# A change to a kernel

A Trainium2 kernel in raw Bass. Each change is traced through the code before it is run; then its result is given, and at the end why.

## The inputs

From the reference program:

~~~python
kernel_name = 'mk_decoder_postln_d2_seqx_r4_9c7732'
~~~

The reference program's inputs, by name, type and shape:

~~~text
x: float32 [16, 256, 256]
ctx_1024: float32 [16, 256, 256]
L0_attn_w_qkv: float32 [256, 768]
L0_attn_w_proj: float32 [256, 256]
L0_attn_b_proj: float32 [256]
L0_xattn_Wi_w: float32 [8, 768]
L0_xattn_Wi_b: float32 [8]
L0_xattn_Wf_w: float32 [8, 768]
L0_xattn_Wf_b: float32 [8]
L0_xattn_gn_w: float32 [256]
L0_xattn_gn_b: float32 [256]
L0_ffn_w_gate: float32 [1024, 256]
L0_ffn_w_up: float32 [1024, 256]
L0_ffn_w_down: float32 [256, 1024]
L1_attn_w_qkv: float32 [256, 768]
L1_attn_w_proj: float32 [256, 256]
L1_attn_b_proj: float32 [256]
L1_xattn_wq_w: float32 [256, 256]
L1_xattn_wq_b: float32 [256]
L1_xattn_wk_w: float32 [256, 256]
L1_xattn_wk_b: float32 [256]
L1_xattn_wv_w: float32 [256, 256]
L1_xattn_wv_b: float32 [256]
L1_xattn_proj_w: float32 [256, 256]
L1_xattn_proj_b: float32 [256]
L1_ffn_W1: float32 [256, 1024]
L1_ffn_b1: float32 [1024]
L1_ffn_W2: float32 [1024, 256]
L1_ffn_b2: float32 [256]
~~~

## The kernel

This version passes the check below. Parts that the changes do not touch are left out, as marked.

~~~python
from contextlib import ExitStack
import numpy as np
import concourse.bass as bass
from concourse import mybir
F32 = mybir.dt.float32
F16 = mybir.dt.float16
BF16 = mybir.dt.bfloat16
ALU = mybir.AluOpType
ACT = mybir.ActivationFunctionType
AX = mybir.AxisListType
P = 128
LANES = 2
BATCH, TOK, DIM = 16, 256, 256
TT = TOK // P
KT = DIM // P
HEADS, HD = 16, 16
MH, MHD = 8, 32
INTER = 1024
IT = INTER // P
PAIRS = HEADS // 2
SLOT = 32
LOOPS = BATCH // LANES
RING = 3
PBUF = 4
MAGIC = 1.5 * 2.0 ** 23
# ... lines 26 to 42 stand in the diff
        for u in range(PAIRS):
            add("exp", a, u)
            if u in (3, 5):
# ... lines 46 to 51 stand in the diff
    add("ctx")
    attention(0)
    add("xT", 1)
    add("gates")
# ... lines 56 to 65 left out
        add("gateup", 0, t)
    for t in range(TT):
        add("hT", 0, t)
    add("down")
# ... lines 70 to 78 stand in the diff
def merged(sides):
    out, ready, at, tensor = [], [0.0] * len(sides), [0] * len(sides), 0.0
    while any(at[i] < len(side) for i, side in enumerate(sides)):
# ... lines 82 to 88 stand in the diff
def side(lane, steps, shift):
    return [(name, lane, occ, unit, shift) for name, occ, unit in steps]
FIRST, SECOND = BATCH_STEPS[:SPLIT], BATCH_STEPS[SPLIT:]
PASSES = LOOPS - 1
REGIONS = [
    (False, 0, side(1, FIRST, 0)),
# ... lines 95 to 116 stand in the diff
    ang = np.arange(TOK, dtype=np.float32)[:, None] * inv[None, :]
    row = np.arange(P) % HD
    cos = np.cos(ang).astype(np.float32).T[row % (HD // 2)]
    sin = np.sin(ang).astype(np.float32).T[row % (HD // 2)] * np.where(row < HD // 2, -1, 1)[:, None].astype(np.float32)
    future = np.where(np.arange(P)[:, None] > np.arange(P)[None, :], np.float32(NEG), np.float32(0))
    sel = np.zeros((P, MH, P), np.float32)
    for part in range(3):
# ... lines 124 to 129 left out
C_ID, C_COS, C_SIN, C_FUT, C_SEL = 0, P, P + TOK, P + 2 * TOK, 2 * P + 2 * TOK
C_ONE = C_SEL + MH * P
C_ALL = C_ONE + TOK
def decoder_kernel(nc, x, ctx, consts, w_qkv0, w_proj0, w_gates, b_gates, w_gate, w_up, w_down,
# ... lines 134 to 136 left out
    with es:
# ... lines 138 to 143 left out
        def lane_sem(name):
            return [sem(f"{name}{i}") for i in range(LANES)]
        W_qkv = [sb("W_qkv0", [P, KT, 3 * DIM]), sb("W_qkv1", [P, KT, 3 * DIM])]
        W_swap = sb("W_swap", [P, KT, 2 * DIM])
        W_x = sb("W_x", [P, 3, KT, DIM])
# ... lines 149 to 154 left out
        W_2 = sb("W_2", [P, IT, DIM])
        col_b = sb("col_b", [P, 2 * KT + IT])
        row_b = sb("row_b", [P, 7, DIM])
        cst = sb("cst", [P, C_FUT])
        ident = cst[:, C_ID:C_ID + P]
        cos = cst[:, C_COS:C_COS + TOK]
        sin = cst[:, C_SIN:C_SIN + TOK]
# ... lines 162 to 172 left out
        XB = lanes("XB", [P, TT, DIM])
        YO = lanes("YO", [P, 2, TT, DIM])
        Y = [v[:, 0] for v in YO]
# ... lines 176 to 178 left out
        XT_ = lanes("XT", [P, KT, TOK])
        CT = lanes("CT", [P, KT, TOK])
        parts = lanes("parts", [P, 2, 2, KT, TOK], F16)
        QS = lanes("QS", [P, HEADS, TOK], F16)
        KS = lanes("KS", [P, PAIRS, TOK], F16)
        VA = lanes("VA", [P, TT, HEADS, SLOT])
        VM = lanes("VM", [P, TT, MH, 64])
        PB = lanes("PB", [P, PBUF, 4 * TOK])
# ... lines 187 to 207 left out
        part_dram = [nc.dram_tensor(f"part_dram{i}", [2, 2, KT, P, TOK], F16, kind="Internal").ap() for i in range(LANES)]
        ctx_dram = [nc.dram_tensor(f"ctx_dram{i}", [2, KT, P, TOK], F16, kind="Internal").ap() for i in range(LANES)]
        xm_dram = [nc.dram_tensor(f"xm_dram{i}", [2, KT, P, TOK], F16, kind="Internal").ap() for i in range(LANES)]
        ring = [es.enter_context(nc.psum_tensor(f"ring{i}", [P, 1024], F32)) for i in range(RING)]
# ... lines 212 to 215 left out
        set_pe = sem("set_pe")
        ring_full = [sem(f"ring_full{i}") for i in range(RING)]
        x_loaded, c_loaded, stored = lane_sem("x_loaded"), lane_sem("c_loaded"), lane_sem("stored")
        xt_ready, ct_ready = lane_sem("xt_ready"), lane_sem("ct_ready")
# ... lines 220 to 227 stand in the diff
        o_ready, ot_ready = lane_sem("o_ready"), lane_sem("ot_ready")
        y_ready, stats, moments = lane_sem("y_ready"), lane_sem("stats"), lane_sem("moments")
        eps_added, rstd_ready, x_ready = lane_sem("eps_added"), lane_sem("rstd_ready"), lane_sem("x_ready")
        g_dve, g_copy, g_abs, g_exp, g_log, m3_ready, gt_ready = (
            lane_sem(n) for n in ("g_dve", "g_copy", "g_abs", "g_exp", "g_log", "m3_ready", "gt_ready"))
        at_ready, eneg_ready, d_ready, c_ready = (lane_sem(n) for n in ("at_ready", "eneg_ready", "d_ready", "c_ready"))
        n_dve, n_sq, n_eps, n_rstd = (lane_sem(n) for n in ("n_dve", "n_sq", "n_eps", "n_rstd"))
        q_dve, xq_ready, xqt_ready = lane_sem("q_dve"), lane_sem("xq_ready"), lane_sem("xqt_ready")
        relu_done, square_done, h_dve, h_mul, hq_ready, hqt_ready = (
            lane_sem(n) for n in ("relu_done", "square_done", "h_dve", "h_mul", "hq_ready", "hqt_ready"))
        h1_ready = lane_sem("h1_ready")
        def flat(lane, at, n):
            return PB[lane][:, :, :].rearrange("p b n -> p (b n)")[:, at:at + n]
        G = [flat(L, 0, 8 * TOK)[0:MH].rearrange("p (n t) -> p n t", n=8) for L in range(LANES)]
        KM = [flat(L, 3072, 1024).bitcast(F16).rearrange("p (h t) -> p h t", h=MH) for L in range(LANES)]
        XQ = [o.rearrange("p t d -> p (t d)")[:, 0:256].bitcast(BF16).rearrange("p (t d) -> p t d", t=TT) for o in O]
# ... lines 244 to 251 stand in the diff
            return flat(lane, 2048 * t, INTER)
        def hid_r(lane, t):
            return flat(lane, 2048 * t + 1024, INTER)
# ... lines 255 to 267 stand in the diff
                "heads": [[(o_ready[L], ATTN, occ + 1)]],
                "oT": [[(ot_ready[L], ATTN, occ + 1)]],
                "proj": [[(y_ready[L], NORMS * TT, (NORM_OF[min(occ, 2)] + 1) * TT)]],
                "gates": [[(g_copy[L], 2, 2)], [(eneg_ready[L], 1, 1)]],
                "decay": [[(d_ready[L], 2 * MH, 4 * unit + 4)]],
                "mix": [[(c_ready[L], MH // 2, unit + 1)]],
                "mixnorm": [[(n_dve[L], N_STEPS, 5)]],
                "quant": [[(xqt_ready[L], 1, 1)]],
# ... lines 276 to 283 stand in the diff
                self.looped, self.first, self.before = looped, first, before
                self.steps, self.used = numbered(steps)
                self.reads = []
                for name, L, occ, unit, shift, _ in self.steps:
                    self.reads += [[(*r, shift) for r in reads] for reads in reads_of(name, L, occ, unit)]
                assert len(self.reads) == self.used
            def uses(self, bank):
                return len(range(bank, self.used, RING))
# ... lines 292 to 294 left out
        regions, before = [], [0] * RING
# ... lines 296 to 316 left out
        def _(sp):
# ... lines 318 to 333 left out
            with nc.allow_non_contiguous_dma(reason="columns of biases, once"):
                for dst, src in loads:
                    sp.dma_start(dst, src).then_inc(loaded, 16)
            sp.wait_ge(loaded, 16 * N_LOAD)
            sp.wait_ge(set_pool, N_POOL)
            sp.wait_ge(set_dve, N_DVE)
            for L in range(LANES):
                sp.sem_inc(stored[L], 16)
            for it, name, L, occ, unit, n, place in walk(sp):
                if name == "ctx":
                    sp.wait_ge(stored[L], it * 16 + 16)
# ... lines 345 to 349 left out
                    sp.wait_ge(ctx_hi[L], it + 1)
                    sp.dma_start(ctx_dram[L][0].rearrange("k p t -> p k t"), parts[L][:, 0, 1]).then_inc(ctx_out[L], 16)
                    sp.wait_ge(ctx_lo[L], it + 1)
                    sp.dma_start(ctx_dram[L][1].rearrange("k p t -> p k t"), parts[L][:, 1, 1]).then_inc(ctx_out[L], 16)
                if name == "xT" and occ == 1:
                    sp.wait_ge(xm_hi[L], it + 1)
                    sp.wait_ge(ctx_out[L], it * 32 + 32)
                    for slot, part in enumerate((0, 1, 0, 1)):
                        src = ctx_dram[L][part].rearrange("k p t -> (k p) t").rearrange("(h r) t -> r h t", r=MHD)
                        sp.dma_start(KM[L][SLOT * slot:SLOT * slot + SLOT, :, :], src).then_inc(ctx_stacked[L], 16)
                    sp.dma_start(xm_dram[L][0].rearrange("k p t -> p k t"), parts[L][:, 0, 0]).then_inc(xm_out[L], 16)
                    sp.wait_ge(xm_lo[L], it + 1)
                    sp.dma_start(xm_dram[L][1].rearrange("k p t -> p k t"), parts[L][:, 1, 0]).then_inc(xm_out[L], 16)
                    sp.wait_ge(xm_out[L], it * 32 + 32)
# ... lines 364 to 392 stand in the diff
                      .then_inc(stored[L], 16)
            for L in range(LANES):
                sp.wait_ge(stored[L], 16 * LOOPS + 16)
        @block.tensor
        def _(pe):
            def claim(place, n):
                region, at = place
                if n >= RING:
                    read(region, at, n - RING)
                return ring[n % RING]
            def read(region, at, n):
                for done, per_batch, count, shift in region.reads[n]:
                    pe.wait_ge(done, (at + shift if shift else at) * per_batch + count)
# ... lines 406 to 408 left out
            def filled(ins, n):
                ins.then_inc(ring_full[n % RING], 1)
# ... lines 411 to 415 left out
            def rows_out(bank, at, w, c0, xt):
                for m in range(KT):
                    for k in range(KT):
                        ins = pe.matmul(bank[:, at + m * TOK:at + (m + 1) * TOK], w[:, k, c0 + m * P:c0 + (m + 1) * P],
                                        xt[:, k, :], start=(k == 0), stop=(k == KT - 1))
                return ins
            def tokens_out(bank, xt, w, n=KT):
                for t in range(TT):
                    for k in range(n):
                        ins = pe.matmul(bank[:, t * DIM:(t + 1) * DIM], xt(k)[:, t * P:(t + 1) * P], w[:, k],
                                        start=(k == 0), stop=(k == n - 1))
                return ins
# ... lines 428 to 432 left out
            for it, name, L, occ, unit, n, place in walk(pe, end_of_pass):
                if name == "ctx":
                    b = claim(place, n)
                    pe.wait_ge(c_loaded[L], it * 16 + 16)
                    filled(turn_x(C[L], b), n)
                elif name == "xT":
                    b = claim(place, n)
                    if occ == 0:
                        pe.wait_ge(x_loaded[L], it * 16 + 16)
# ... lines 442 to 472 stand in the diff
                                            QS[L][0:96, 2 * unit + j, t * P:(t + 1) * P], KS[L][0:96, unit, :],
                                            start=True, stop=True)
                    filled(ins, n)
                elif name == "negmax":
                    b = claim(place, n)[:, :].bitcast(F16)
                    pe.wait_ge(nm_hi[L], it * ATTN + occ + 1)
                    pe.wait_ge(nm_lo[L], it * ATTN + occ + 1)
# ... lines 480 to 483 left out
                elif name == "exp":
                    b = claim(place, n)
                    if unit == 0:
                        pe.wait_ge(nm_row[L], (it * ATTN + occ) * 32 + 32)
# ... lines 488 to 493 left out
                elif name == "pv":
                    pe.wait_ge(exp_done[L], (it * ATTN + occ) * PAIRS + 2 * unit + 2)
                    if unit == 0:
                        pe.wait_ge(v_ready[L], it * ATTN + occ + 1)
                    if unit:
                        pe.wait_ge(u_ready[L], it * ACC_USES + ACC_AT[occ] + unit)
                    for t in range(TT):
                        for j in range(4):
                            src = PB[L][:, (2 * unit + j // 2) % PBUF, :]
                            at = (j % 2) * 512 + t * TOK
# ... lines 504 to 506 left out
                    ins.then_inc(pv_done[L], 1)
                elif name == "heads" or name == "mixnorm":
                    b = claim(place, n)
                    pe.wait_ge(u_ready[L], it * ACC_USES + (ACC_AT[occ] if name == "heads" else ACC_MIX) + 4)
# ... lines 511 to 515 left out
                elif name == "oT":
                    b = claim(place, n)
                    pe.wait_ge(o_ready[L], it * ATTN + occ + 1)
                    filled(turn_x(O[L], b), n)
                elif name == "proj":
                    b = claim(place, n)
                    pe.wait_ge(ot_ready[L], it * ATTN + occ + 1)
                    filled(tokens_out(b, lambda k: OT[L][:, k, :], W_o[:, occ]), n)
                elif name == "gates":
                    b = claim(place, n)
                    pe.wait_ge(xt_ready[L], it * XT + 2)
                    pe.wait_ge(ct_ready[L], it + 1)
                    pe.matmul(b[0:40, 0:TOK], b_g[:, :], ones[0:1, :], start=True, stop=False)
                    for k in range(6):
                        src = XT_[L][:, k, :] if k < KT else CT[L][:, k % KT, :]
# ... lines 531 to 537 left out
                elif name == "decay":
# ... lines 539 to 541 left out
                    for j in range(2):
                        h, at = 2 * unit + j, 512 * j
# ... lines 544 to 548 left out
                elif name == "mix":
# ... lines 550 to 553 left out
                    for j in range(2):
                        h, at = 2 * unit + j, 512 * j
# ... lines 556 to 559 left out
                elif name == "mixv":
                    pe.wait_ge(c_ready[L], it * 4 + unit + 1)
                    pe.wait_ge(vm_ready[L], it + 1)
                    pe.wait_ge(u_ready[L], it * ACC_USES + ACC_MIX + unit)
# ... lines 564 to 569 left out
                    ins.then_inc(pv_done[L], 1)
# ... lines 571 to 587 left out
                elif name == "hT":
                    b = claim(place, n)[:, :].bitcast(BF16)
                    pe.wait_ge(hq_ready[L], it * TT + unit + 1)
                    for i in range(IT):
                        ins = pe.transpose(b[:, i * P:(i + 1) * P], HQ[L][:, unit, i * P:(i + 1) * P], identb[:, :])
                    filled(ins, n)
                elif name == "down":
                    b = claim(place, n)
                    pe.wait_ge(hqt_ready[L], it * TT + TT)
                    filled(tokens_out(b, lambda k: HQT[L][:, k, :], W_dn, IT), n)
# ... lines 598 to 613 stand in the diff
                region, at = place
                act.wait_ge(ring_full[n % RING], region.fills(n, at))
                return ring[n % RING]
            act.wait_ge(set_pool, N_POOL)
            act.wait_ge(set_dve, N_DVE)
            for it, name, L, occ, unit, n, place in walk(act):
                if name == "ctx":
# ... lines 621 to 625 left out
                    act.activation(VM[L][:, :, :, 0:MHD].rearrange("p t h d -> p (t h) d"),
                                   C[L][:, :, :].rearrange("p t (h d) -> p (t h) d", d=MHD), ACT.Copy)\
                       .then_inc(vm_ready[L], 1)
                elif name == "xT":
                    b = full(place, n)
                    if occ == 1:
                        act.activation(parts[L][:, 0, 0].rearrange("p k t -> p (k t)"), b[:, 0:512], ACT.Copy)\
# ... lines 633 to 658 stand in the diff
                elif name == "exp":
                    b = full(place, n)
                    if unit >= PBUF:
                        act.wait_ge(pv_done[L], it * ACC_USES + ACC_AT[occ] + (unit - PBUF) // 2 + 1)
                    act.activation(PB[L][:, unit % PBUF, :], b[:, :], ACT.Exp, scale=HD ** -0.5)\
                       .then_inc(exp_done[L], 1)
                elif name in ("pv", "mixv"):
                    k = (ACC_AT[occ] if name == "pv" else ACC_MIX) + unit
                    act.wait_ge(pv_done[L], it * ACC_USES + k + 1)
# ... lines 668 to 673 left out
                elif name == "gates":
                    b = full(place, n)
                    act.activation(G[L][:, 0, :], b[32:40, 0:TOK], ACT.Copy).then_inc(g_copy[L], 1)
                    act.activation(G[L][:, 5, :], b[0:8, 0:TOK], ACT.Copy).then_inc(g_copy[L], 1)
# ... lines 678 to 682 left out
                    act.activation(G[L][:, 3, :], G[L][:, 2, :], ACT.Ln, bias=1.0).then_inc(g_log[L], 1)
# ... lines 684 to 687 left out
                elif name == "decay":
                    b = full(place, n)
                    act.wait_ge(at_ready[L], it + 1)
                    for j in range(2):
# ... lines 692 to 695 left out
                        act.activation(D[:, TOK:], b[:, 512 * j + TOK:512 * j + 384], ACT.Exp,
                                       bias=aT[L][:, 1, h:h + 1]).then_inc(d_ready[L], 1)
# ... lines 698 to 706 left out
                elif name == "hT":
                    b = full(place, n)[:, :].bitcast(BF16)
                    act.activation(HQT[L][:, :, unit * P:(unit + 1) * P],
                                   b[:, 0:1024].rearrange("p (i t) -> p i t", t=P), ACT.Copy)\
# ... lines 711 to 718 stand in the diff
        def _(dve):
            def full(place, n):
                region, at = place
                dve.wait_ge(ring_full[n % RING], region.fills(n, at))
                return ring[n % RING]
# ... lines 724 to 738 left out
            qk = W_qkv[0][:, :, 0:2 * DIM].rearrange("p k (h two r) -> p k h two r", two=2, r=HD // 2)
# ... lines 740 to 762 left out
            def layer_norm(it, L, norm):
                k = it * NORMS + norm
                for t in range(TT):
                    dve.wait_ge(y_ready[L], k * TT + t + 1)
                    dve.bn_stats(st[L][:, t], Y[L][:, t]).then_inc(stats[L], 1)
                dve.wait_ge(stats[L], k * TT + TT)
                dve.tensor_copy(spare[:, 0:1], st[L][:, 0, 0:1])
                for t in range(TT):
                    dve.bn_aggr(mv[L][:, t], st[L][:, t]).then_inc(moments[L], 1)
                dve.wait_ge(moments[L], k * TT + TT)
                dve.tensor_scalar(ve[L][:, :], mv[L][:, :, 1], EPS, None, ALU.add).then_inc(eps_added[L], 1)
                dve.wait_ge(rstd_ready[L], k + 1)
                for t in range(TT):
                    dve.tensor_scalar(X[L][:, t], Y[L][:, t], mv[L][:, t, 0:1], rstd[L][:, t:t + 1],
                                      ALU.subtract, ALU.mult).then_inc(x_ready[L], 1)
            def flat2(a):
                return a.rearrange("p a b -> p (a b)")
            for it, name, L, occ, unit, n, place in walk(dve):
                if name == "ctx":
                    dve.wait_ge(ctx_hi[L], it + 1)
                    dve.wait_ge(ct_ready[L], it + 1)
                    dve.tensor_tensor(flat2(parts[L][:, 1, 1]), flat2(CT[L][:, :, :]), flat2(parts[L][:, 0, 1]), ALU.subtract)\
                       .then_inc(ctx_lo[L], 1)
                elif name == "xT" and occ == 1:
                    dve.wait_ge(xm_hi[L], it + 1)
# ... lines 788 to 823 stand in the diff
                                      b[:, :].rearrange("p (a k) -> p a k", a=4), AX.X, ALU.max, negate=True)\
                       .then_inc(max_done[L], 1)
                elif name == "negmax":
                    k = it * ATTN + occ
                    src = nm[L][:, :, :].rearrange("p h t -> p t h")
                    dve.wait_ge(max_done[L], k * PAIRS + PAIRS)
                    dve.tensor_copy(nm2[L][:, :, 0, :], src).then_inc(nm_hi[L], 1)
                    dve.wait_ge(nm_hi[L], k + 1)
                    dve.tensor_tensor(nm2[L][:, :, 1, :], src, nm2[L][:, :, 0, :], ALU.subtract).then_inc(nm_lo[L], 1)
                elif name == "heads":
                    b = full(place, n)[:, :].rearrange("p (h c) -> p h c", c=SLOT)
                    sums = rs[L][:, :, :].rearrange("p t h -> p (t h)")
                    k = it * ATTN + occ
                    dve.reciprocal(sums, b[:, :, HD]).then_inc(rs_ready[L], 1)
                    dve.wait_ge(rs_ready[L], k + 1)
# ... lines 839 to 851 stand in the diff
                    def step(ins):
                        ins.then_inc(g_dve[L], 1)
                    dve.wait_ge(g_copy[L], it * 2 + 2)
                    dve.wait_ge(g_log[L], it + 1)
                    step(dve.scalar_tensor_tensor(out=Gl[:, 4, :], in0=Gl[:, 0, :], scalar=0.0, in1=Gl[:, 3, :],
                                                  op0=ALU.min, op1=ALU.subtract))
# ... lines 858 to 860 left out
                    dve.tensor_tensor(GT[L][0:MH, :], Gl[:, 5, :], Gl[:, 6, :], ALU.subtract).then_inc(gt_ready[L], 1)
# ... lines 862 to 878 left out
                elif name == "mix":
# ... lines 880 to 882 left out
                    dve.scalar_tensor_tensor(out=D, in0=b[:, :].rearrange("p (j n) -> p j n", j=2)[:, :, 0:384],
                                             scalar=MHD ** -0.5,
                                             in1=D,
                                             op0=ALU.mult, op1=ALU.mult).then_inc(c_ready[L], 1)
                elif name == "mixnorm":
                    b = full(place, n)[:, :].rearrange("p (h c) -> p h c", c=64)
                    k = it * N_STEPS
                    heads = TT * MH
# ... lines 891 to 925 left out
                    dve.wait_ge(xb_ready[L], it * 5 + 2)
                    dve.tensor_tensor(flat2(Y[L]), flat2(Y[L]), flat2(XB[L][:, :, :]), ALU.add)\
                       .then_inc(y_ready[L], TT)
                    layer_norm(it, L, 1)
                elif name == "quant":
# ... lines 931 to 934 left out
                    dve.wait_ge(x_ready[L], (it * NORMS + 2) * TT)
# ... lines 936 to 945 left out
                    for t in range(TT):
                        dve.wait_ge(q_dve[L], k + 5 + t)
                        dve.tensor_scalar(XQ[L][:, t], Y[L][:, t], MAGIC, None, ALU.subtract).then_inc(xq_ready[L], 1)
# ... lines 949 to 955 left out
                elif name == "gateup":
# ... lines 957 to 963 left out
                    dve.tensor_tensor(H, hid_r(L, t), b[:, :], ALU.mult).then_inc(h_mul[L], 1)
# ... lines 965 to 981 left out
                    dve.tensor_scalar(HQ[L][:, t], H, MAGIC, None, ALU.subtract).then_inc(hq_ready[L], 1)
                elif name == "down":
                    b = full(place, n)
                    dve.wait_ge(h_dve[L], it * TT * H_STEPS + TT * H_STEPS)
                    for t in range(TT):
                        dve.scalar_tensor_tensor(out=Y[L][:, t], in0=b[:, t * DIM:(t + 1) * DIM], scalar=h_s[L][:, t, 5:6],
                                                 in1=X[L][:, t], op0=ALU.mult, op1=ALU.add).then_inc(y_ready[L], 1)
                    layer_norm(it, L, 2)
        @block.gpsimd
        def _(pool):
# ... lines 992 to 996 left out
            for L in range(LANES):
# ... lines 998 to 1000 left out
                setup(pool.memset(VA[L][:, :, :, :], 0.0))
                setup(pool.memset(VM[L][:, :, :, :], 0.0))
            pool.wait_ge(set_pool, 3 + 5 * LANES)
            for L in range(LANES):
                setup(pool.memset(VA[L][:, :, :, HD:HD + 1], 1.0))
                setup(pool.memset(VM[L][:, :, :, MHD:MHD + 1], 1.0))
# ... lines 1007 to 1013 stand in the diff
                    pool.wait_ge(x_loaded[L], it * 16 + 16)
                pool.tensor_tensor(XB[L][:, :, :], X[L][:, :, :], row_b[:, bias:bias + 1, :].to_broadcast([P, TT, DIM]),
                                   ALU.add).then_inc(xb_ready[L], 1)
            def inverse_root(it, L, norm):
                k = it * NORMS + norm
# ... lines 1019 to 1035 stand in the diff
                    pool.tensor_tensor(vr[L][:, :], vr[L][:, :], half[:, 0:TT * MH], ALU.pow).then_inc(n_rstd[L], 1)
                    inverse_root(it, L, 1)
def kernel(**inputs):
    import numpy as _np
# ... lines 1040 to 1045 left out
    gates = _np.zeros((3 * DIM, 40), a["L0_xattn_Wi_w"].dtype)
# ... lines 1047 to 1069 left out
~~~

## The check

Each version is built for the chip and then run in the instruction-level simulator with its race detector on. The run must end, and the outputs must be finite and agree with the reference within bounds. A version can fail by a data race, a semaphore race, a deadlock, NaN or inf, wrong values, a read of memory that it has not written, or a refusal by the build. The simulator fills memory that was never written with NaN and refuses most reads of bytes that still belong to an earlier tile.

## Change 1, to the kernel above

~~~diff
--- before.py
+++ after.py
@@ -26,17 +26,23 @@
 EPS = 1e-5
 NEG = -1e30
 ATTN, XT, NORMS = 3, 5, 6
-COST = {"ctx": (0.9, 3), "xT": (0.9, 2.0), "qkv": (6, 14), "max": (0.5, 1.1), "negmax": (0.2, 6), "exp": (0.5, 1.0),
+COST = {"ctx": (0.9, 3), "xT": (0.9, 2.0), "qk0": (3.5, 3.5), "qk": (1.8, 1.8), "v": (1.8, 7), "max": (0.5, 1.1), "negmax": (0.2, 6), "exp": (0.5, 1.0),
         "pv": (1.1, 1.1), "heads": (1, 3), "oT": (0.5, 1.6), "proj": (1.8, 5.5), "gates": (3, 10), "decay": (0.5, 1),
         "mix": (0.4, 1.3), "mixv": (1, 1.3), "mixnorm": (1, 13), "quant": (0.3, 1.5), "gateup": (2, 5), "hT": (0.7, 1.6),
-        "down": (1.8, 5.5), "up1": (3.5, 4), "down1": (3.5, 8)}
+        "down": (1.8, 5.5), "up1": (1.8, 1.8), "down1": (1.8, 1.8)}
 def lane_steps():
     out = []
     def add(name, occ=0, unit=0):
         out.append((name, occ, unit))
     def attention(a):
-        add("xT", (0, 2, 3)[a])
-        add("qkv", a)
+        if a < 2:
+            add("xT", (0, 2)[a])
+            add("qk", a, 0)
+            add("qk", a, 1)
+            add("v", a)
+        else:
+            add("xT", 3)
+            add("qk", a, 0)
         for u in range(PAIRS):
             add("max", a, u)
         add("negmax", a)
@@ -46,6 +52,9 @@
                 add("pv", a, (u - 3) // 2)
         add("pv", a, 2)
         add("pv", a, 3)
+        if a == 1:
+            add("qk", 2, 1)
+            add("v", 2)
         add("heads", a)
         add("oT", a)
         add("proj", a)
@@ -70,9 +79,10 @@
     attention(1)
     attention(2)
     add("xT", 4)
-    add("up1", 0, 0)
-    add("up1", 0, 1)
-    add("down1")
+    for u in range(4):
+        add("up1", 0, u)
+    for t in range(TT):
+        add("down1", 0, t)
     return out
 BATCH_STEPS = lane_steps()
 SPLIT = BATCH_STEPS.index(("xT", 2, 0))
@@ -82,7 +92,8 @@
         i = min((max(ready[i], tensor), ready[i], i) for i, side in enumerate(sides) if at[i] < len(side))[-1]
         name, lane, occ, unit, shift = sides[i][at[i]]
         start = max(ready[i], tensor)
-        tensor, ready[i] = start + COST[name][0], start + COST[name][1]
+        held, until = COST["qk0" if (name, occ) == ("qk", 0) else name]
+        tensor, ready[i] = start + held, start + until
         out.append(sides[i][at[i]])
         at[i] += 1
     return out
@@ -95,22 +106,20 @@
     (True, 0, merged([side(0, BATCH_STEPS, 0), side(1, SECOND, 0) + side(1, FIRST, 1)])),
     (False, PASSES, merged([side(0, BATCH_STEPS, 0), side(1, SECOND, 0)])),
 ]
-RING_USES = {"ctx": 1, "xT": 1, "max": 1, "negmax": 1, "exp": 1, "heads": 1, "oT": 1, "proj": 1, "gates": 2,
+RING_USES = {"qk": 1, "v": 1, "ctx": 1, "xT": 1, "max": 1, "negmax": 1, "exp": 1, "heads": 1, "oT": 1, "proj": 1, "gates": 2,
              "decay": 1, "mix": 1, "mixnorm": 1, "quant": 1, "gateup": 2, "hT": 1, "down": 1, "up1": 1, "down1": 1}
-def ring_uses(name, occ):
-    return (3, 2, 2)[occ] if name == "qkv" else RING_USES.get(name, 0)
 def numbered(steps):
     out, used = [], 0
     for step in steps:
         out.append((*step, used))
-        used += ring_uses(step[0], step[2])
+        used += RING_USES.get(step[0], 0)
     return out, used
 NORM_OF = (0, 3, 4)
 ACC_AT, ACC_MIX, ACC_USES = (0, 8, 12), 4, 16
 G_STEPS, N_STEPS, Q_STEPS, H_STEPS = 6, 13, 9, 7
 N_POOL = 3 + 7 * LANES
 N_DVE = 3 + 4 + 2 * PAIRS + 2 * KT + 13
-HI_STEPS = 4
+HI_STEPS = 2
 def shape_constants():
     ident = np.eye(P, dtype=np.float32)
     inv = (1.0 / np.float32(10000.0) ** (np.arange(0, HD, 2, dtype=np.float32) / np.float32(HD))).astype(np.float32)
@@ -220,8 +229,9 @@
         ctx_hi, ctx_lo, ctx_out, ctx_stacked = (lane_sem(n) for n in ("ctx_hi", "ctx_lo", "ctx_out", "ctx_stacked"))
         xm_hi, xm_lo, xm_out, xm_stacked = (lane_sem(n) for n in ("xm_hi", "xm_lo", "xm_out", "xm_stacked"))
         vm_ready, xb_ready = lane_sem("vm_ready"), lane_sem("xb_ready")
-        rot_a, rot_b, rot = lane_sem("rot_a"), lane_sem("rot_b"), lane_sem("rot")
-        hi_ready, lo_ready, part_out, stacked = (lane_sem(n) for n in ("hi_ready", "lo_ready", "part_out", "stacked"))
+        rot_parts, rot = lane_sem("rot_parts"), lane_sem("rot")
+        hi_ready, lo_ready, part_out, stacked = (
+            [lane_sem(f"{n}_{j}") for j in "qk"] for n in ("hi_ready", "lo_ready", "part_out", "stacked"))
         v_ready, max_done, nm_hi, nm_lo = (lane_sem(n) for n in ("v_ready", "max_done", "nm_hi", "nm_lo"))
         nmT_ready, nm_row = lane_sem("nmT_ready"), lane_sem("nm_row")
         exp_done, pv_done, u_ready, rs_ready = (lane_sem(n) for n in ("exp_done", "pv_done", "u_ready", "rs_ready"))
@@ -244,8 +254,8 @@
         XQT = [v[:, 0].bitcast(BF16).rearrange("p (k t) -> p k t", k=KT) for v in XT_]
         HQ = [flat(L, 0, 4096).rearrange("p (t n) -> p t n", t=TT)[:, :, 1024:1536].bitcast(BF16) for L in range(LANES)]
         HQT = [v[:, :, :].rearrange("p g t -> p (g t)").bitcast(BF16).rearrange("p (i t) -> p i t", i=IT) for v in U]
-        def rot_t(lane, n):
-            return flat(lane, 1024 * n, 1024)
+        def rot_t(lane, j, n):
+            return flat(lane, 1536 * j + 512 * n, 512)
         def decay(lane, h):
             return flat(lane, 384 * h, 384)
         def hid(lane, t):
@@ -255,13 +265,12 @@
         def hid1(lane, i):
             return flat(lane, TOK * i, TOK)
         def reads_of(name, L, occ, unit):
-            rot = [(rot_a[L], 1, 1)], [(rot_b[L], 1, 1)]
-            low = [(lo_ready[L], ATTN * HI_STEPS, (occ + 1) * HI_STEPS)]
-            v = [(v_ready[L], ATTN, occ + 1)]
+            j = unit if name == "qk" else 0
             return {
                 "ctx": [[(ct_ready[L], 1, 1), (ctx_hi[L], 1, 1)]],
                 "xT": [[(xt_ready[L], XT, occ + 1)] + [(xm_hi[L], 1, 1)] * (occ == 1)],
-                "qkv": [*rot, v] if occ == 0 else [low, v],
+                "qk": [[(lo_ready[j][L], ATTN * HI_STEPS, (occ + 1) * HI_STEPS) if occ else (rot_parts[L], 4, 2 * j + 2)]],
+                "v": [[(v_ready[L], ATTN, occ + 1)]],
                 "max": [[(max_done[L], ATTN * PAIRS, occ * PAIRS + unit + 1)]],
                 "negmax": [[(nmT_ready[L], ATTN, occ + 1)]],
                 "exp": [[(exp_done[L], ATTN * PAIRS, occ * PAIRS + unit + 1)]],
@@ -276,8 +285,8 @@
                 "gateup": [[(relu_done[L], TT, unit + 1)], [(h_mul[L], TT, unit + 1)]],
                 "hT": [[(hqt_ready[L], TT, unit + 1)]],
                 "down": [[(y_ready[L], NORMS * TT, 3 * TT)]],
-                "up1": [[(h1_ready[L], IT, 4 * unit + 4)]],
-                "down1": [[(y_ready[L], NORMS * TT, 6 * TT)]],
+                "up1": [[(h1_ready[L], IT, 2 * unit + 2)]],
+                "down1": [[(y_ready[L], NORMS * TT, 5 * TT + unit + 1)]],
             }.get(name, [])
         class Region:
             def __init__(self, looped, first, steps, before):
@@ -364,29 +373,33 @@
                     for slot, part in enumerate((0, 0, 1, 1)):
                         src = xm_dram[L][part].rearrange("k p t -> (k p) t").rearrange("(h r) t -> r h t", r=MHD)
                         sp.dma_start(QM[L][SLOT * slot:SLOT * slot + SLOT, :, :], src).then_inc(xm_stacked[L], 16)
-                if name == "qkv":
-                    n = it * ATTN + occ
-                    sp.wait_ge(hi_ready[L], n * HI_STEPS + HI_STEPS)
-                    sp.dma_start(part_dram[L][0].rearrange("a k p t -> p a k t"), parts[L][:, 0]).then_inc(part_out[L], 16)
-                    sp.wait_ge(lo_ready[L], n * HI_STEPS + HI_STEPS)
-                    sp.dma_start(part_dram[L][1].rearrange("a k p t -> p a k t"), parts[L][:, 1]).then_inc(part_out[L], 16)
-                    sp.wait_ge(part_out[L], n * 32 + 32)
-                    for slot, part in enumerate((0, 1, 0)):
-                        src = part_dram[L][part, 1].rearrange("k p t -> (k p) t").rearrange("(h r) t -> r h t", r=SLOT)
-                        sp.dma_start(KS[L][SLOT * slot:SLOT * slot + SLOT, :, :], src).then_inc(stacked[L], 16)
-                    for slot, part in enumerate((0, 0, 1)):
-                        for odd in range(2):
-                            src = part_dram[L][part, 0].rearrange("k p t -> (k p) t")\
-                                .rearrange("(h two r) t -> two r h t", two=2, r=HD)[odd]
-                            at = SLOT * slot + HD * odd
-                            sp.dma_start(QS[L][at:at + HD, odd::2, :], src).then_inc(stacked[L], 16)
+                if name == "qk":
+                    n, j = it * ATTN + occ, unit
+                    for part, ready in enumerate((hi_ready[j][L], lo_ready[j][L])):
+                        sp.wait_ge(ready, n * HI_STEPS + HI_STEPS)
+                        sp.dma_start(part_dram[L][part, j].rearrange("k p t -> p k t"), parts[L][:, part, j])\
+                          .then_inc(part_out[j][L], 16)
+                    if (occ, j) == (2, 1):
+                        sp.wait_ge(pv_done[L], it * ACC_USES + ACC_AT[1] + 4)
+                    sp.wait_ge(part_out[j][L], n * 32 + 32)
+                    part_rows = [part_dram[L][part, j].rearrange("k p t -> (k p) t") for part in range(2)]
+                    if j:
+                        for slot, part in enumerate((0, 1, 0)):
+                            sp.dma_start(KS[L][SLOT * slot:SLOT * slot + SLOT, :, :],
+                                         part_rows[part].rearrange("(h r) t -> r h t", r=SLOT)).then_inc(stacked[1][L], 16)
+                    else:
+                        for slot, part in enumerate((0, 0, 1)):
+                            for odd in range(2):
+                                src = part_rows[part].rearrange("(h two r) t -> two r h t", two=2, r=HD)[odd]
+                                at = SLOT * slot + HD * odd
+                                sp.dma_start(QS[L][at:at + HD, odd::2, :], src).then_inc(stacked[0][L], 16)
                 if name == "negmax":
                     n = it * ATTN + occ
                     sp.wait_ge(nmT_ready[L], n + 1)
                     for part in range(2):
                         sp.dma_start(QS[L][96 + part:97 + part, :, :], nmT[L][HEADS * part:HEADS * part + HEADS, :])\
                           .then_inc(nm_row[L], 16)
-                if name == "down1":
+                if (name, unit) == ("down1", TT - 1):
                     row = (it * LANES + L) * TOK
                     sp.wait_ge(x_ready[L], (it * NORMS + NORMS) * TT)
                     sp.dma_start(out[bass.ds(row, TOK), :].rearrange("(t p) d -> p t d", p=P), X[L][:, :, :])\
@@ -442,31 +455,27 @@
                     else:
                         pe.wait_ge(x_ready[L], (it * NORMS + (0, 1, 3, 4, 5)[occ]) * TT)
                     filled(turn_x(X[L], b), n)
-                elif name == "qkv":
-                    b = claim(place, n)
-                    pe.wait_ge(xt_ready[L], it * XT + (1, 3, 4)[occ])
-                    w = W_qkv[min(occ, 1)]
-                    if occ == 2:
+                elif name == "qk":
+                    b = claim(place, n)
+                    j = unit
+                    if (occ, j) == (2, 1):
                         pe.wait_ge(ct_ready[L], it + 1)
-                        rows_out(b, 0, W_x[:, 0], 0, XT_[L])
-                        filled(rows_out(b, 512, W_x[:, 1], 0, CT[L]), n)
+                        filled(rows_out(b, 0, W_x[:, 1], 0, CT[L]), n)
                     else:
-                        rows_out(b, 0, w, 0, XT_[L])
-                        filled(rows_out(b, 512, w, DIM, XT_[L]), n)
-                    n += 1
-                    b = claim(place, n)
-                    if occ == 0:
-                        rows_out(b, 0, W_swap, 0, XT_[L])
-                        filled(rows_out(b, 512, W_swap, DIM, XT_[L]), n)
-                        n += 1
-                        b = claim(place, n)
+                        pe.wait_ge(xt_ready[L], it * XT + (1, 3, 4)[occ])
+                        ins = rows_out(b, 0, W_x[:, 0] if occ == 2 else W_qkv[occ], j * DIM, XT_[L])
+                        if occ == 0:
+                            ins = rows_out(b, 512, W_swap, j * DIM, XT_[L])
+                        filled(ins, n)
+                elif name == "v":
+                    b = claim(place, n)
                     src = CT[L] if occ == 2 else XT_[L]
-                    wv_ = W_x[:, 2] if occ == 2 else w[:, :, 2 * DIM:]
-                    filled(tokens_out(b, lambda k: src[:, k, :], wv_), n)
+                    filled(tokens_out(b, lambda k: src[:, k, :], W_x[:, 2] if occ == 2 else W_qkv[occ][:, :, 2 * DIM:]), n)
                 elif name == "max":
                     b = claim(place, n)
                     if unit == 0:
-                        pe.wait_ge(stacked[L], (it * ATTN + occ) * 144 + 144)
+                        pe.wait_ge(stacked[0][L], (it * ATTN + occ) * 96 + 96)
+                        pe.wait_ge(stacked[1][L], (it * ATTN + occ) * 48 + 48)
                     for j in range(2):
                         for t in range(TT):
                             ins = pe.matmul(b[:, j * 512 + t * TOK:j * 512 + (t + 1) * TOK],
@@ -598,16 +607,20 @@
                 elif name == "up1":
                     b = claim(place, n)
                     pe.wait_ge(xt_ready[L], it * XT + 5)
-                    for m in range(4):
+                    for m in range(2):
                         for k in range(KT):
-                            c = (4 * unit + m) * P
+                            c = (2 * unit + m) * P
                             ins = pe.matmul(b[:, m * TOK:(m + 1) * TOK], W_1[:, k, c:c + P], XT_[L][:, k, :],
                                             start=(k == 0), stop=(k == KT - 1))
                     filled(ins, n)
                 elif name == "down1":
                     b = claim(place, n)
-                    pe.wait_ge(h1_ready[L], it * IT + IT)
-                    filled(tokens_out(b, lambda k: hid1(L, k), W_2, IT), n)
+                    if unit == 0:
+                        pe.wait_ge(h1_ready[L], it * IT + IT)
+                    for k in range(IT):
+                        ins = pe.matmul(b[:, 0:DIM], hid1(L, k)[:, unit * P:(unit + 1) * P], W_2[:, k],
+                                        start=(k == 0), stop=(k == IT - 1))
+                    filled(ins, n)
         @block.scalar
         def _(act):
             def full(place, n):
@@ -633,26 +646,26 @@
                            .then_inc(xm_hi[L], 1)
                     ins = act.activation(XT_[L][:, :, :].rearrange("p k t -> p (k t)"), b[:, 0:512], ACT.Copy)
                     ins.then_inc(xt_ready[L], 1)
-                elif name == "qkv":
-                    hi = parts[L][:, 0].rearrange("p a k t -> p (a k t)")
+                elif name == "qk":
+                    j = unit
+                    hi = parts[L][:, 0, j].rearrange("p k t -> p (k t)")
                     if occ == 0:
                         act.wait_ge(ctx_out[L], it * 32 + 32)
-                        act.wait_ge(rot[L], it + 1)
-                        act.activation(hi, rot_t(L, 2), ACT.Copy).then_inc(hi_ready[L], HI_STEPS)
-                        n += 1
+                        act.wait_ge(rot[L], it * 2 + j + 1)
+                        act.activation(hi, rot_t(L, j, 2), ACT.Copy).then_inc(hi_ready[j][L], HI_STEPS)
                     elif occ == 1:
                         b = full(place, n)
-                        act.activation(hi, b[:, :], ACT.Copy).then_inc(hi_ready[L], HI_STEPS)
+                        act.activation(hi, b[:, 0:512], ACT.Copy).then_inc(hi_ready[j][L], HI_STEPS)
                     else:
                         b = full(place, n)
-                        for j in range(4):
-                            act.activation(hi[:, j * TOK:(j + 1) * TOK], b[:, j * TOK:(j + 1) * TOK], ACT.Identity,
-                                           bias=col_b[:, j:j + 1]).then_inc(hi_ready[L], 1)
-                    if occ < 2:
-                        b = full(place, n + 1)
-                        act.activation(VA[L][:, :, :, 0:HD].rearrange("p t h d -> p (t h) d"),
-                                       b[:, 0:512].rearrange("p (n d) -> p n d", d=HD), ACT.Copy)\
-                           .then_inc(v_ready[L], 1)
+                        for k in range(KT):
+                            act.activation(hi[:, k * TOK:(k + 1) * TOK], b[:, k * TOK:(k + 1) * TOK], ACT.Identity,
+                                           bias=col_b[:, KT * j + k:KT * j + k + 1]).then_inc(hi_ready[j][L], 1)
+                elif name == "v" and occ < 2:
+                    b = full(place, n)
+                    act.activation(VA[L][:, :, :, 0:HD].rearrange("p t h d -> p (t h) d"),
+                                   b[:, 0:512].rearrange("p (n d) -> p n d", d=HD), ACT.Copy)\
+                       .then_inc(v_ready[L], 1)
                 elif name == "negmax":
                     b = full(place, n)[:, :].bitcast(F16)
                     act.activation(nmT[L][:, :], b[0:32, 0:TOK], ACT.Copy).then_inc(nmT_ready[L], 1)
@@ -711,8 +724,8 @@
                        .then_inc(hqt_ready[L], 1)
                 elif name == "up1":
                     b = full(place, n)
-                    for m in range(4):
-                        i = 4 * unit + m
+                    for m in range(2):
+                        i = 2 * unit + m
                         act.activation(hid1(L, i), b[:, m * TOK:(m + 1) * TOK], ACT.Relu,
                                        bias=col_b[:, 2 * KT + i:2 * KT + i + 1]).then_inc(h1_ready[L], 1)
         @block.vector
@@ -788,36 +801,38 @@
                     dve.wait_ge(xt_ready[L], it * XT + 2)
                     dve.tensor_tensor(flat2(parts[L][:, 1, 0]), flat2(XT_[L][:, :, :]), flat2(parts[L][:, 0, 0]), ALU.subtract)\
                        .then_inc(xm_lo[L], 1)
-                elif name == "qkv":
-                    hi = parts[L][:, 0].rearrange("p a k t -> p (a k t)")
-                    lo = parts[L][:, 1].rearrange("p a k t -> p (a k t)")
-                    k = it * ATTN + occ
+                elif name == "qk":
+                    j = unit
+                    hi = parts[L][:, 0, j].rearrange("p k t -> p (k t)")
+                    lo = parts[L][:, 1, j].rearrange("p k t -> p (k t)")
+                    done = (it * ATTN + occ) * HI_STEPS + HI_STEPS
+                    b = full(place, n)
                     if occ == 0:
-                        for j, (table, done) in enumerate(((cos, rot_a), (sin, rot_b))):
-                            b = full(place, n + j)
-                            table = table.rearrange("p (a t) -> p a t", a=1).to_broadcast([P, 4, TOK])
-                            dve.tensor_tensor(rot_t(L, j).rearrange("p (a t) -> p a t", a=4),
-                                              b[:, :].rearrange("p (a t) -> p a t", a=4), table, ALU.mult)\
-                               .then_inc(done[L], 1)
-                        dve.wait_ge(hi_ready[L], k * HI_STEPS + HI_STEPS)
-                        dve.wait_ge(rot[L], it + 1)
+                        for m, table in enumerate((cos, sin)):
+                            table = table.rearrange("p (a t) -> p a t", a=1).to_broadcast([P, KT, TOK])
+                            dve.tensor_tensor(rot_t(L, j, m).rearrange("p (a t) -> p a t", a=KT),
+                                              b[:, 512 * m:512 * m + 512].rearrange("p (a t) -> p a t", a=KT), table,
+                                              ALU.mult).then_inc(rot_parts[L], 1)
+                        dve.wait_ge(hi_ready[j][L], done)
+                        dve.wait_ge(rot[L], it * 2 + j + 1)
                         dve.wait_ge(ctx_out[L], it * 32 + 32)
-                        dve.tensor_tensor(lo, rot_t(L, 2), hi, ALU.subtract).then_inc(lo_ready[L], HI_STEPS)
+                        dve.tensor_tensor(lo, rot_t(L, j, 2), hi, ALU.subtract).then_inc(lo_ready[j][L], HI_STEPS)
                     elif occ == 1:
-                        b = full(place, n)
-                        dve.wait_ge(hi_ready[L], k * HI_STEPS + HI_STEPS)
-                        dve.tensor_tensor(lo, b[:, :], hi, ALU.subtract).then_inc(lo_ready[L], HI_STEPS)
+                        dve.wait_ge(hi_ready[j][L], done)
+                        dve.tensor_tensor(lo, b[:, 0:512], hi, ALU.subtract).then_inc(lo_ready[j][L], HI_STEPS)
                     else:
-                        b = full(place, n)
-                        dve.wait_ge(hi_ready[L], k * HI_STEPS + HI_STEPS)
-                        for j in range(4):
-                            dve.scalar_tensor_tensor(out=lo[:, j * TOK:(j + 1) * TOK], in0=b[:, j * TOK:(j + 1) * TOK],
-                                                     scalar=col_b[:, j:j + 1], in1=hi[:, j * TOK:(j + 1) * TOK],
-                                                     op0=ALU.add, op1=ALU.subtract).then_inc(lo_ready[L], 1)
-                        b = full(place, n + 1)
-                        bias = row_b[:, 5:6, :].to_broadcast([P, TT, DIM])
-                        dve.tensor_tensor(VA[L][:, :, :, 0:HD], b[:, 0:512].rearrange("p (t h d) -> p t h d", t=TT, d=HD),
-                                          bias.rearrange("p t (h d) -> p t h d", d=HD), ALU.add).then_inc(v_ready[L], 1)
+                        dve.wait_ge(hi_ready[j][L], done)
+                        for k in range(KT):
+                            c = slice(k * TOK, (k + 1) * TOK)
+                            dve.scalar_tensor_tensor(out=lo[:, c], in0=b[:, c], scalar=col_b[:, KT * j + k:KT * j + k + 1],
+                                                     in1=hi[:, c], op0=ALU.add, op1=ALU.subtract)\
+                               .then_inc(lo_ready[j][L], 1)
+                elif name == "v" and occ == 2:
+                    b = full(place, n)
+                    dve.wait_ge(pv_done[L], it * ACC_USES + ACC_AT[1] + 4)
+                    bias = row_b[:, 5:6, :].to_broadcast([P, TT, DIM])
+                    dve.tensor_tensor(VA[L][:, :, :, 0:HD], b[:, 0:512].rearrange("p (t h d) -> p t h d", t=TT, d=HD),
+                                      bias.rearrange("p t (h d) -> p t h d", d=HD), ALU.add).then_inc(v_ready[L], 1)
                 elif name == "max":
                     b = full(place, n)
                     dve.tensor_reduce(nm[L][:, 2 * unit:2 * unit + 2, :].rearrange("p h t -> p (h t)"),
@@ -839,13 +854,18 @@
                     dve.tensor_tensor(O[L].rearrange("p t (h d) -> p (t h) d", d=HD), b[:, :, 0:HD],
                                       sums.rearrange("p (h d) -> p h d", d=1).to_broadcast([P, TT * HEADS, HD]),
                                       ALU.mult).then_inc(o_ready[L], 1)
-                elif name in ("proj", "down1"):
-                    b = full(place, n)
-                    norm = NORM_OF[occ] if name == "proj" else 5
-                    dve.wait_ge(xb_ready[L], it * 5 + (1, 0, 0, 3, 4, 5)[norm])
-                    dve.tensor_tensor(flat2(Y[L]), b[:, 0:512], flat2(XB[L][:, :, :]), ALU.add)\
-                       .then_inc(y_ready[L], TT)
+                elif name == "proj":
+                    b = full(place, n)
+                    norm = NORM_OF[occ]
+                    dve.wait_ge(xb_ready[L], it * 5 + (1, 3, 4)[occ])
+                    dve.tensor_tensor(flat2(Y[L]), b[:, 0:512], flat2(XB[L][:, :, :]), ALU.add).then_inc(y_ready[L], TT)
                     layer_norm(it, L, norm)
+                elif name == "down1":
+                    b = full(place, n)
+                    dve.wait_ge(xb_ready[L], it * 5 + 5)
+                    dve.tensor_tensor(Y[L][:, unit], b[:, 0:DIM], XB[L][:, unit, :], ALU.add).then_inc(y_ready[L], 1)
+                    if unit == TT - 1:
+                        layer_norm(it, L, 5)
                 elif name == "gates":
                     Gl = G[L]
                     g = it * G_STEPS
@@ -1007,7 +1027,7 @@
             assert 3 + 7 * LANES == N_POOL
             pool.wait_ge(set_pool, N_POOL)
             pool.wait_ge(set_dve, N_DVE)
-            def residual(it, L, at, norms, bias):
+            def residual(it, L, norms, bias):
                 if norms:
                     pool.wait_ge(x_ready[L], (it * NORMS + norms) * TT)
                 else:
@@ -1019,17 +1039,17 @@
                 pool.wait_ge(eps_added[L], k + 1)
                 pool.tensor_tensor(rstd[L][:, :], ve[L][:, :], half[:, 0:TT], ALU.pow).then_inc(rstd_ready[L], 1)
             for it, name, L, occ, unit, n, place in walk(pool):
-                if name == "qkv":
-                    if occ == 0:
-                        pool.wait_ge(rot_a[L], it + 1)
-                        pool.wait_ge(rot_b[L], it + 1)
-                        pool.tensor_tensor(rot_t(L, 2), rot_t(L, 0), rot_t(L, 1), ALU.add).then_inc(rot[L], 1)
-                    residual(it, L, occ, NORM_OF[occ], (0, 2, 3)[occ])
+                if name == "qk" and occ == 0:
+                    j = unit
+                    pool.wait_ge(rot_parts[L], it * 4 + 2 * j + 2)
+                    pool.tensor_tensor(rot_t(L, j, 2), rot_t(L, j, 0), rot_t(L, j, 1), ALU.add).then_inc(rot[L], 1)
+                if name == "max" and unit == 0:
+                    residual(it, L, NORM_OF[occ], (0, 2, 3)[occ])
                 elif name == "gates":
-                    residual(it, L, 0, 1, 1)
+                    residual(it, L, 1, 1)
                 elif name == "up1" and unit == 0:
-                    residual(it, L, 0, 5, 4)
-                elif name in ("proj", "down", "down1"):
+                    residual(it, L, 5, 4)
+                elif name in ("proj", "down") or (name, unit) == ("down1", 1):
                     inverse_root(it, L, {"proj": NORM_OF[occ], "down": 2, "down1": 5}[name])
                 elif name == "mixnorm":
                     pool.wait_ge(n_dve[L], it * N_STEPS + 11)
~~~

### Trace

1. The hunks, in order:
   - COST and `lane_steps`: `qkv` becomes `qk` 0, `qk` 1 and `v`. For attention 2, `qk(2,1)` and `v(2)` move up between `pv(1,3)` and `heads(1)`. `up1` becomes four units and `down1` two.
   - `merged`, `RING_USES`, `HI_STEPS = 2`.
   - Semaphores: `rot_parts` replaces `rot_a`/`rot_b`. `hi_ready`, `lo_ready`, `part_out` and `stacked` gain an index j.
   - `rot_t(lane, j, n)` is 512 wide in PB; `reads_of` changes.
   - SP: DMAs per half, and a `pv_done` wait before the early KS load.
   - PE, ACT, DVE: split branches.
   - Pool: `rot` per half; `residual` moves to `max` unit 0; `inverse_root` runs at `down1` unit 1.

2. Ring bookkeeping. Does `assert len(self.reads) == self.used` hold? `qk`, `v`, `up1` and `down1` each use 1 slot, and `reads_of` gives each one list. Every name has a COST entry, with `qk0` chosen for occ 0. `BATCH_STEPS.index(("xT", 2, 0))` still exists, since `add("xT", (0, 2)[a])` produces it. It holds.

3. Rotation. DVE makes two `rot_parts` increments per half, so four a batch. For it=0, j=0 pool waits for 2, and for j=1 it waits for 4. At it=3, j=1 it waits for 16. The ring read `(rot_parts[L], 4, 2 * j + 2)` agrees. `rot` counts two a batch and ACT waits for `it * 2 + j + 1`. The chain DVE products, pool sum, ACT hi, DVE lo has no cycle. `rot_t` for j=1, n=2 is 1536+1024=2560 to 3072, so it stops below KM at 3072. The halves do not overlap.

4. Could an exp overwrite `rot_t` in PB while it is read? The first exp needs `ring_full`. PE filled that slot after `nm_row`, after the max steps, after both `stacked` waits, and SP issued those loads after `lo_ready`. DVE's last read of `rot_t(L, j, 2)` is the instruction that increments `lo_ready`. Closed.

5. Split counts. At occ 0 and 1 one instruction adds `HI_STEPS`=2; at occ 2 the `range(KT)` loop adds 1 twice. For it=0, occ=2 the target is 2*2+2=6, for each j separately. `qk(2,1)` running before `qk(2,0)` disturbs nothing, because j has its own semaphores and within each j the order is occ 0, 1, 2. `part_out[j]` rises 32 per occ and the wait is `n * 32 + 32`, the full total. `stacked[0]` gets 3*2*16=96 and `stacked[1]` 3*16=48, as PE waits.

6. The early K: may KS be overwritten while attention 1 reads it? Max matmuls read `KS[L][0:96...]`, and exp matmuls read `KS` too. SP does `sp.wait_ge(pv_done[L], it * ACC_USES + ACC_AT[1] + 4)`, which is 12 at it=0: attention 0 gives 4, mixv 4, attention 1 four more. The last pv follows every exp matmul on PE, and the Trainium skill's TensorE page states that matmuls complete in program order. So KS is free.

7. Are the staging buffers free for that K? ACT rewrites `parts[L][:, 0, 1]` after `full(place, n)`. PE filled this slot after its `stacked[1]` wait for occ 1, which follows SP's `part_out[1]` wait. So both the outbound DMA from `parts` and the read of `part_dram[L][part, 1]` have landed before either is rewritten. DVE's lo follows `hi_ready`. The next batch's ctx staging comes after attention 2's exps on ACT, which imply the same chain.

8. The early V: DVE writes VA at occ 2, which attention 1's pv reads. `dve.wait_ge(pv_done[L], it * ACC_USES + ACC_AT[1] + 4)` stands before the write, and PE waits on `v_ready` = 3it+3 before pv of attention 2. ACT's writes at occ 0 and 1 follow earlier pv evacuations, which wait on `pv_done`. The PE `v` branch drops no wait it needs: for occ 2 the `ct_ready` wait is in the adjacent `qk(2,1)` on PE, and for occ 0 and 1 `xt_ready` is waited in `qk`.

9. Is something aliased with KS, VA or parts live in `heads(1)`, `oT` or `proj`? The printed views place O inside YO and XQ inside O; OT's allocation is not printed. No printed line shows an overlap.

10. PSUM. The skill's PSUM page makes any two engines on one bank and quadrant a collision, reads included. In `qk` at occ 1 and 2, ACT reads `b` first, and DVE waits for the full `hi_ready` count before its PSUM read. At occ 0 only DVE reads the bank; ACT reads `rot_t` in SBUF. `v` has one reader. `claim` waits for `lo_ready`, later than ACT's read. `rows_out` closes each accumulation group before the next in the bank starts, so clearing bits does not harm finished data.

11. `up1`: unit u fills blocks 2u and 2u+1 in 512 columns. ACT reads the same, with bias `2 * KT + i`. h1 totals are 2, 4, 6, 8 and PE waits for 8 at `down1` unit 0; unit 1 follows on PE.

12. `down1`: each unit adds 1 to `y_ready`, reaching 11 then 12 at it=0, matching `5 * TT + unit + 1`. Could DVE's write to `Y[L][:, 0]` meet norm 4's reads of Y? It waits `xb_ready` 5, whose residual waited `x_ready` for 5*TT; each increment comes from the instruction reading Y. `layer_norm` runs once, at unit 1, as do pool's `inverse_root` and SP's store.

13. Residual move: `xb_ready` still counts occ 0, gates, occ 1, occ 2, up1 as 1 to 5, and `proj` waits for (1, 3, 4)[occ]. XB is rewritten only after an `x_ready` or `x_loaded` that follows its last reader. X is overwritten by the norm only after `proj` has waited for XB.

14. Deadlock: SP's new wait needs `pv(1,3)`, an earlier step in the lane's list. All printed waits look to the same or an earlier step, with the within-step chains acyclic. The lane's order is preserved by `merged`.

15. Builder: six semaphores are added (14 removed, 20 made), with roughly 140 in sight. Operand widths and partitions match. Hidden lines might still name a removed symbol, but nothing printed does.

16. The riskiest new access is the early KS and VA refill during attention 1; it is closed by the two `pv_done` waits for 12. The remaining doubt lies in the unprinted allocations. The forecast is that the version passes.

Verdict before the run: it passes the check (chance of passing: 83 in 100).

### Result

The version passed the check.

## Why change 1 passed

A near version failed with a data race:

~~~text
RaceCondition: Single-core race (core 0)
WRITE(out_0) without proper synchronization with prior op WRITE(out_0) that updates stored1 to 32, but this WRITE only waited on stored1 >= 16. Both are SDMA packets (numbered per (queue, engine) ring, over the whole run, in the order their producers registered them): prior is packets on HWDGE queue of SP (qSPDynamicHW) engines 0,1,2,3,4,5,6,7,8,9,10,11,12,13,14,15 (#115 on engine 0); current is packets on HWDGE queue of SP (qSPDynamicHW) engines 0,1,2,3,4,5,6,7,8,9,10,11,12,13,14,15 (#116 on engine 0): same ring (engine 0), but no packet from #115 up to (not including) #116 carries DMB or WB, [cut]
[cut]
~~~

From that version to this one:

~~~diff
--- before.py
+++ after.py
@@ -400,5 +400,5 @@
                         sp.dma_start(QS[L][96 + part:97 + part, :, :], nmT[L][HEADS * part:HEADS * part + HEADS, :])\
                           .then_inc(nm_row[L], 16)
-                if name == "down1":
+                if (name, unit) == ("down1", TT - 1):
                     row = (it * LANES + L) * TOK
                     sp.wait_ge(x_ready[L], (it * NORMS + NORMS) * TT)
~~~

The output store is where the split of `down1` could most easily break. That step now occurs once per token tile, units 0 and 1 with `TT` = 2, and SP walks both. `if (name, unit) == ("down1", TT - 1):` lets only unit 1 issue the store, so each lane and batch writes its rows of `out` once.

In the near version `if name == "down1":` is true for both units. Both compute the same `row` and wait on the same `x_ready` target (12 at it=0); nothing between the two stores waits on `stored`. The message shows this: the setup `sem_inc` makes `stored1` 16, the prior WRITE(out_0) raises it to 32, and the next one had waited only for 16. They sit on one ring as #115 and #116, with no barrier packet from the first up to the second.

The deciding rule is the Trainium skill's DMA page, and the message agrees: one queue or engine does not order one DMA write after another to the same bytes; for two stores on SP's queue, as here, a wait on the full completion count between them does. That `stored` would then gain 32 a batch against waits that expect 16 follows from the code; its later effects were not run.

The early refill of `KS` and `VA` is held by the two waits on `pv_done` (12 at it=0), and K's restaging by the `stacked` and `part_out` waits.

On a chip. No chip run of this version is shown, and a pass in the simulator leaves that open.

The trace in hindsight. Step 12 decided it, noting that at unit 1 the norm, `inverse_root` "and SP's store" run once, though it quoted neither the guard nor the race without it. Steps 6 to 8 close the early refill; 12 for `pv_done`, 96 and 48 for `stacked`, 11 and 12 for `y_ready` all recount.

Step 9 is false in "The printed views place O inside YO": the printed view takes only `Y` from `YO`, and the definition of `O` is left out. Step 6's claim that exp matmuls read `KS` too rests on left-out lines; only max prints its read, `KS[L][0:96...]`. The pass settles for the checker step 9's doubt about overlaps and step 15's about hidden uses of removed names.

To carry over. When a step is split into units, check every engine's branch on that step's name, DMA queues included: an action due once per batch needs a unit guard, or its DMA writes repeat with no completion wait between them.
